# Token tower: attention, eight-expert layer, state-space layer, routed top-two experts

A Trainium2 kernel in raw Bass, and a series of changes to it. Each change is traced through the code, then its result is given.

The kernel takes eight sequences of 1024 tokens through embedding, attention, an eight-expert layer, a state-space layer and a top-two router over 64 experts. The scalar, tensor and vector engines each have their own stream of `unit` calls: unit 0 is peeled, three loop trips run two units each, and two more units are peeled at the end, so that one unit does the front of sequence `q` beside the back of `prev`. Most SBUF buffers of a sequence and the two `outp` PSUM banks are chosen by the parity of the sequence, while the four `wide` and two `trp` banks are shared. Order between engines comes from semaphores, and in the units the methods of `Group` derive most thresholds from the sequence number; `step` on the vector engine waits for the instruction it is given before the next. Each half of the tokens is then routed in blocks of 128 rows through the chosen experts, and the gated results are added to `h_all`.

## The inputs

The reference program's inputs, by name, type and shape:

~~~text
x: int32 [8, 1024]
L0_tok_emb1: float32 [128, 64]
L0_tok_emb2: float32 [128, 64]
L0_tok_W: float32 [64, 128]
L0_tok_b: float32 [64]
L0_ffn_W1: float32 [64, 256]
L0_ffn_b1: float32 [256]
L0_ffn_Wg: float32 [256, 8]
L0_ffn_bg: float32 [8]
L0_ffn_Wd: float32 [8, 256, 64]
L0_ffn_bd: float32 [8, 64]
L1_attn_w1: float32 [128, 64]
L1_attn_b1: float32 [128]
L1_attn_wd: float32 [128, 1, 5]
L1_attn_bd: float32 [128]
L1_attn_gamma: float32 [128]
L1_attn_beta: float32 [128]
L1_attn_rmean: float32 [128]
L1_attn_rvar: float32 [128]
L1_attn_A: float32 [128]
L1_attn_Bm: float32 [128, 8]
L1_attn_Cm: float32 [128, 8]
L1_attn_Dv: float32 [128]
L1_attn_w2: float32 [64, 128]
L1_attn_b2: float32 [64]
L1_ffn_Wr: float32 [64, 64]
L1_ffn_br: float32 [64]
L1_ffn_W1: float32 [64, 64, 128]
L1_ffn_b1: float32 [64, 128]
L1_ffn_W2: float32 [64, 128, 64]
L1_ffn_b2: float32 [64, 64]
~~~

## The kernel

This version passes the check below. Parts that the changes do not touch are left out, as marked.

~~~python
from contextlib import ExitStack
import concourse.bass as bass
from concourse import mybir
ALU = mybir.AluOpType
ACT = mybir.ActivationFunctionType
AX = mybir.AxisListType.X
F32 = mybir.dt.float32
BF16 = mybir.dt.bfloat16
F16 = mybir.dt.float16
I32 = mybir.dt.int32
U32 = mybir.dt.uint32
P = 128
D = 64
SEQS, SEQ = 8, 1024
T = SEQ // P
HALVES = 2
TH = SEQS * T // HALVES
VOCAB = 128
HID = 256
CH = HID // P
E8 = 8
TAPS = 5
STATE = 8
EX = 64
HID2 = 128
TOP = 2
LN_EPS = 1e-5
BN_EPS = 1e-5
BLOCKS = TH * P * TOP // P + EX
GROUP = 4
GROUPS = BLOCKS // GROUP
SLOTS = BLOCKS * P
W65 = D + 1
PARTS = 3
EX_BITS = 6
STAGE_E = 16
RSQRT_SEED = 0x5F3759DF
def lm_tower(nc, a, out):
    ctx = ExitStack()
    with ctx:
        def sb(name, shape, dt=F32):
            return ctx.enter_context(nc.sbuf_tensor(name, shape, dt))
        def sem(name):
            return ctx.enter_context(nc.semaphore(name))
        idx_dram = nc.dram_tensor("idx_dram", [2, SEQS * SEQ], BF16)
        xs_dram = [nc.dram_tensor(f"xs_dram{h}", [SLOTS, 2 * D], F16) for h in range(HALVES)]
        ys_dram = [nc.dram_tensor(f"ys_dram{h}", [SLOTS, D], F32) for h in range(HALVES)]
# ... lines 48 to 108 left out
        def early(rows_, cols, dt=F32):
            v = gst[0:rows_, used[0] // (EX * (TH + 1) // 2), used[0] % (EX * (TH + 1) // 2):][:, 0:cols]
            used[0] += cols
            return v if dt == F32 else v.bitcast(dt)
# ... lines 113 to 151 left out
        wide = [ctx.enter_context(nc.psum_tensor(f"wide{i}", [P, 512], F32)) for i in range(4)]
        trp = [ctx.enter_context(nc.psum_tensor(f"trp{i}", [P, 512], F32)) for i in range(2)]
        outp = [ctx.enter_context(nc.psum_tensor(f"outp{i}", [P, 512], F32)) for i in range(2)]
        ids_loaded = sem("ids_loaded")
        w_loaded = sem("w_loaded")
        bd_loaded = sem("bd_loaded")
        moe_loaded = sem("moe_loaded")
        consts = sem("consts")
        seg_done = sem("seg_done")
        bd_zero = sem("bd_zero")
        zero_ready = sem("zero_ready")
        zero_stored = sem("zero_stored")
        ids_ready = sem("ids_ready")
        idx_stored = sem("idx_stored")
        idx_loaded = [sem(f"idx_loaded{s}") for s in range(2)]
        setup_t = sem("setup_t")
        setup_c = sem("setup_c")
        table_mm = sem("table_mm")
        table_ready = sem("table_ready")
        bn_var = sem("bn_var")
        bn_rstd = sem("bn_rstd")
        decay_ready = sem("decay_ready")
        setup_done = sem("setup_done")
        LN = ("attention", "experts8", "ssm", "router")
        hot_ready, ctx_done = sem("hot_ready"), sem("ctx_done")
        xn_ready = [sem(f"xn_ready_{name}") for name in LN]
        tr_ready = [sem(f"tr_ready_{name}") for name in LN]
        xt_ready = [sem(f"xt_ready_{name}") for name in LN]
        fd_ready, selp_ready, d_done = sem("fd_ready"), sem("selp_ready"), sem("d_done")
        conv_done, scan_done = sem("conv_done"), sem("scan_done")
        tok_mm, s_ready, pv_done = sem("tok_mm"), sem("s_ready"), sem("pv_done")
        h_ready, flog_ready, d_ready = sem("h_ready"), sem("flog_ready"), sem("d_ready")
        selt_mm, bd_ready, u_ready = sem("selt_mm"), sem("bd_ready"), sem("u_ready")
        mout_ready, rlog_ready = sem("mout_ready"), sem("rlog_ready")
        tanh_done, exp_done = sem("tanh_done"), sem("exp_done")
        gelu_done, fexp_done, selt_done = sem("gelu_done"), sem("fexp_done"), sem("selt_done")
        silu1_done, silu2_done, xn_saved = sem("silu1_done"), sem("silu2_done"), sem("xn_saved")
        dve_step, waits_passed = sem("dve_step"), sem("waits_passed")
        picks_ready, place_mm, cnt_mm, cnt_ready = sem("picks_ready"), sem("place_mm"), sem("cnt_mm"), sem("cnt_ready")
        eb_ready, expert_mm, expert_ready, rows_ready = sem("eb_ready"), sem("expert_mm"), sem("expert_ready"), sem("rows_ready")
        gdiff_ready, gexp_done = sem("gdiff_ready"), sem("gexp_done")
        scattered = [sem(f"scattered{k}") for k in range(HALVES)]
        gathered = [sem(f"gathered{k}") for k in range(HALVES * TH // T)]
# ... lines 195 to 200 left out
        N_SETUP_LOADS = 27
        TURNED = (3, 1, 1, 1)
        SJ = 2 * T
        LAST = SEQS - 1
        UNIT_LOOPS = SEQS // 2 - 1
        def row(v):
            return v.rearrange("(a n) -> a n", a=1)
        def bcast_rows(v, n):
            return row(v).to_broadcast([n, v.shape[0]])
        class Group:
            def __init__(self, i, n):
                self.i, self.n = i, n
            def __add__(self, k):
                return self.n + k if self.i is None else 2 * self.i + (self.n + k)
            def count(self, per, k):
                return self.n * per + k if self.i is None else self.i * (2 * per) + (self.n * per + k)
            def of_parity(self):
                return self.n // 2 + 1 if self.i is None else self.i + (self.n // 2 + 1)
            def tiles(self):
                return slice(self.n * T, (self.n + 1) * T) if self.i is None else bass.ds(self.i * (2 * T) + self.n * T, T)
            def before(self):
                return Group(self.i, self.n - 1)
            def after(self):
                return Group(self.i, self.n + 1)
        def parity(g):
            return g.n % 2
        def turn_bank(stage, k):
            return (k % 2, 0, 1, 1)[stage]
        SSM_AT = 5
        ZEROS = SLOTS * D // P // (TH * D)
        def experts(eng, half, g):
            at = slice(g.n, g.n + 1) if g.i is None else bass.ds(g.i * 2 + g.n, 1)
            packed = eng.value_load(expert[half][0:1, at])
            return packed, unpacked(eng, packed)
        def unpacked(eng, packed):
            return [eng.snap((packed >> (EX_BITS * j)) & (EX - 1)) for j in range(GROUP)]
        def pipeline(eng, *steps):
            ahead = len(steps) - 1
# ... lines 239 to 251 left out
        def alone(eng):
            eng.sem_inc(waits_passed, 1)
        block = ctx.enter_context(nc.Block())
        @block.sync
        def _(sp):
# ... lines 257 to 271 left out
            for dst, src in loads:
                sp.dma_start(dst, src).then_inc(w_loaded, 16)
            for c in range(CH):
                sp.dma_start(ffn_b1[:, c:c + 1], a["L0_ffn_b1"].rearrange("(c p a) -> c p a", p=P, a=1)[c]).then_inc(bd_loaded, 16)
                sp.dma_start(ffn_wd[:, c, :, :], a["L0_ffn_Wd"][:, c * P:(c + 1) * P, :].rearrange("e p d -> p e d")).then_inc(bd_loaded, 16)
            sp.wait_ge(bd_zero, 1)
            for t in range(T):
                sp.dma_start(ffn_bd[t * E8:(t + 1) * E8, t, :], a["L0_ffn_bd"]).then_inc(bd_loaded, 16)
            sp.wait_ge(ids_ready, 1)
            for k in range(2):
                sp.dma_start(idx_dram[k, :].rearrange("(t p) -> t p", p=P), ids_b[:, k, :]).then_inc(idx_stored, 16)
            sp.wait_ge(idx_stored, 32)
            def load_idx(n):
                sp.dma_start(idx_row[:, :, n % 2 * SEQ:(n % 2 + 1) * SEQ],
                             idx_dram[:, n * SEQ:(n + 1) * SEQ].rearrange("(a k) n -> a k n", a=1).to_broadcast([P, 2, SEQ])
                             ).then_inc(idx_loaded[n % 2], 16)
            for n in range(2):
                load_idx(n)
            sp.wait_ge(zero_ready, 1)
            zero_cols = TH * D
            per = SLOTS * D // P // zero_cols
            for k in range(HALVES):
                for i in range(per):
                    sp.dma_start(xs_dram[k][:, :].bitcast(F32).rearrange("(p r) d -> p (r d)", p=P)[:, i * zero_cols:(i + 1) * zero_cols],
                                 zeros).then_inc(zero_stored, 16)
            sp.dma_start(moe_w2[:, :, :], a["L1_ffn_W2"].rearrange("e k n -> k e n")).then_inc(moe_loaded, 16)
            for c in range(EX // STAGE_E):
                if c:
                    sp.wait_ge(w1_split, c)
                w = a["L1_ffn_W1"][c * STAGE_E:(c + 1) * STAGE_E].rearrange("e k n -> k e n")
                for k in range(2):
# ... lines 303 to 309 left out
            for half in range(HALVES):
# ... lines 311 to 316 left out
                def load(i, u):
                    sp.dma_start(xb[:, u, :, :].rearrange("p j d -> p (j d)"),
                                 src[bass.ds(2 * i + u, 1)].rearrange("a p n -> p (a n)")).then_inc(xb_loaded[u], 16)
                def store(i, u, back=0):
                    sp.wait_ge(yb_ready, 2 * i + (half * GROUPS + u + 3 - 2 * back))
                    sp.dma_start(dst[bass.ds(2 * i + (u - 2 * back), 1)].rearrange("a p n -> p (a n)"),
                                 yb[:, u, :, :].rearrange("p j d -> p (j d)")).then_inc(yb_stored[u], 16)
# ... lines 324 to 345 left out
        def _(pool):
            pool.memset(ident[:, :], 0.0).then_inc(consts, 1)
            pool.memset(before[:, :], 1.0).then_inc(consts, 1)
            pool.memset(ones[:, :], 1.0).then_inc(consts, 1)
            pool.wait_ge(consts, 3)
# ... lines 351 to 354 left out
            pool.iota(iota_p[:, :], [[0, 1]], base=0, channel_multiplier=1,
                      allow_small_or_imprecise_dtypes=True).then_inc(consts, 1)
            pool.iota(iota_e[:, :], [[1, EX]], base=0, channel_multiplier=0,
                      allow_small_or_imprecise_dtypes=True).then_inc(consts, 1)
            pool.iota(rank_e8[:, :], [[-1, E8]], base=E8, channel_multiplier=0,
                      allow_small_or_imprecise_dtypes=True).then_inc(consts, 1)
            pool.wait_ge(consts, 8)
            pool.tensor_copy(ident16[:, :], ident[:, :]).then_inc(consts, 1)
# ... lines 363 to 365 left out
            for c in range(EX // STAGE_E):
                pool.wait_ge(w1_loaded, 32 * (c + 1))
                for part in range(PARTS):
                    dst = moe_w1[:, part, c * STAGE_E:(c + 1) * STAGE_E, :].rearrange("p e n -> p (e n)")
                    pool.tensor_copy(dst, moe_w1f).then_inc(split_step, 1)
                    at += 1
                    pool.wait_ge(split_step, at)
                    if part < PARTS - 1:
                        pool.tensor_tensor(moe_w1f, moe_w1f, dst, ALU.subtract).then_inc(split_step, 1)
                        at += 1
                        pool.wait_ge(split_step, at)
                pool.sem_inc(w1_split, 1)
            for half in range(HALVES):
# ... lines 379 to 400 left out
        def _(act):
# ... lines 402 to 408 left out
            def evacuate(q, stage):
                s = parity(q)
                for k, dst in enumerate((xt, xt_high, xt_low)[0:TURNED[stage]]):
                    act.wait_ge(tr_ready[stage], q.count(TURNED[stage], k + 1))
                    act.activation(dst[s][:, :], trp[turn_bank(stage, k)][:, :].bitcast(F16), ACT.Copy).then_inc(xt_ready[stage], 1)
            def tanh(q):
                s = parity(q)
                act.wait_ge(tok_mm, q + 1)
                act.activation(h[s][:, :, :].rearrange("p t d -> p (t d)"), outp[s][:, :], ACT.Tanh).then_inc(tanh_done, 1)
            def exponentials(q, first, last, earlier=True):
                for i in range(first, last):
                    act.wait_ge(s_ready, q.count(SJ, i + 1))
                    if i >= 4 or earlier:
                        act.wait_ge(pv_done, q.count(SJ, i - 3))
                    act.activation(ering[:, i % 4, :], wide[i % 4][:, :], ACT.Exp, scale=D ** -0.5).then_inc(exp_done, 1)
            def gelu(q):
                for c in range(CH):
                    for g in range(2):
                        b = c * 2 + g
                        act.wait_ge(h_ready, q.count(4, b + 1))
                        act.activation(ht[:, parity(q), c, g * 512:(g + 1) * 512], wide[b][:, :], ACT.Gelu,
                                       bias=ffn_b1[:, c:c + 1]).then_inc(gelu_done, 1)
            def gate_exp(q):
                s = parity(q)
                act.wait_ge(fd_ready, q + 1)
                act.activation(fe[s][:, :, :], fd[s][:, :, :], ACT.Exp).then_inc(fexp_done, 1)
            def selection(q):
                s = parity(q)
                act.wait_ge(selt_mm, q + 1)
                act.activation(selt[s][:, :], outp[s][0:T * E8, 64:64 + P], ACT.Copy).then_inc(selt_done, 1)
            def silu1(q):
                for g in range(2):
                    act.wait_ge(u_ready, q.count(2, g + 1))
                    act.activation(up[:, parity(q), pad + g * 512:pad + (g + 1) * 512], trp[g][:, :], ACT.Silu,
                                   bias=ssm_col[:, 0:1]).then_inc(silu1_done, 1)
            def silu2(q):
                s = parity(q)
                act.wait_ge(conv_done, q + 1)
                act.activation(ysilu[s], yconv[s], ACT.Silu, bias=ssm_bn[:, 1:2], scale=ssm_bn[:, 0:1]).then_inc(silu2_done, 1)
            def save_rows(q):
                act.activation(xn_all[:, q.tiles(), :], xs[parity(q)][:, :, 1:3, :].rearrange("p t k d -> p t (k d)"),
                               ACT.Copy).then_inc(xn_saved, 1)
            def unit(q, front=True, back=True, pre=True):
                prev = q.before()
                if front:
                    evacuate(q, 0)
                    exponentials(q, 0, SSM_AT + 3, earlier=back)
                if back:
                    evacuate(prev, 2)
                    silu1(prev)
                if front:
                    exponentials(q, SSM_AT + 3, 2 * T, earlier=back)
                if back:
                    silu2(prev)
                if front:
                    evacuate(q, 1)
                    gelu(q)
                    gate_exp(q)
                if back:
                    evacuate(prev, 3)
                    save_rows(prev)
                if pre:
                    tanh(q.after())
                if front:
                    selection(q)
            def route(half):
                for k in range(4):
                    act.wait_ge(cnt_mm, 4 * half + k + 1)
                    bank = (trp + outp)[k]
                    act.activation(cnt[:, 16 * k:16 * (k + 1), 1:TH + 1],
                                   bank[:, :].rearrange("p (e t) -> p e t", t=TH), ACT.Copy).then_inc(cnt_ready, 1)
                act.wait_ge(gdiff_ready, half + 1)
                act.activation(gates[:, half * TH:(half + 1) * TH, 2], gates[:, half * TH:(half + 1) * TH, 2],
                               ACT.Exp).then_inc(gexp_done, 1)
            act.wait_ge(setup_done, 1)
            act.wait_ge(bd_loaded, 16 * (2 * CH + T))
            tanh(Group(None, 0))
            unit(Group(None, 0), back=False)
# ... lines 487 to 495 left out
                def turned(g):
                    u = parity(g)
                    act.wait_ge(xbt_mm, g + (half * GROUPS + 1))
                    act.activation(xbt[:, u, :], trp[u][:, 0:GROUP * P // 2].bitcast(F16), ACT.Copy).then_inc(xbt_ready, 1)
                def hidden(g):
                    u = parity(g)
                    _, es = experts(act, half, g)
                    act.wait_ge(hb_mm, g + (half * GROUPS + 1))
                    for j, e in enumerate(es):
                        last = act.activation(hbt[:, u, j * P:(j + 1) * P], wide[u][:, j * P:(j + 1) * P], ACT.Relu,
                                              bias=moe_b1[:, bass.ds(e, 1)])
                    last.then_inc(hb_ready, 1)
                pipeline(act, turned, hidden)
        @block.tensor
        def _(pe):
# ... lines 511 to 518 left out
            for k in range(2):
                pe.matmul(outp[k][:, 0:D], emb_t[k * D:(k + 1) * D, :], tok_wt[k * D:(k + 1) * D, :],
                          start=True, stop=True).then_inc(table_mm, 1)
            pe.wait_ge(table_ready, 1)
            pe.wait_ge(setup_c, 4)
            pe.wait_ge(setup_done, 1)
            pe.wait_ge(bd_loaded, 16 * (2 * CH + T))
            def transposes(q, stage, after_ssm=True):
                pe.wait_ge(xn_ready[stage], q + 1)
                if stage == 1 and after_ssm:
                    pe.wait_ge(silu1_done, q.count(2, 0))
                for k in range(TURNED[stage]):
                    if k == 2:
                        pe.wait_ge(xt_ready[stage], q.count(TURNED[stage], 1))
                    alone(pe)
                    for t in range(T):
                        first = (1, 0, 2)[k]
                        rows_ = xs[parity(q)][:, t, first:first + 2, :].rearrange("p k d -> p (k d)")
                        last = pe.transpose(trp[turn_bank(stage, k)][:, :].bitcast(F16)[:, t * P:(t + 1) * P], rows_, ident16[:, :])
                    last.then_inc(tr_ready[stage], 1)
            def xt_there(q, stage):
                pe.wait_ge(xt_ready[stage], q.count(TURNED[stage], TURNED[stage]))
            def by_parts(out_, weights, moving, weights_move=False):
                for part in range(PARTS):
                    w = weights(part)
                    last = pe.matmul(out_, moving if weights_move else w, w if weights_move else moving,
                                     start=(part == 0), stop=(part == PARTS - 1))
                return last
            def embedding(q):
                s = parity(q)
                pe.wait_ge(hot_ready, q + 1)
                for t in range(T):
                    for k in range(2):
                        for part in range(3):
                            last = pe.matmul(outp[s][:, t * D:(t + 1) * D], hot[s][:, k, t * P:(t + 1) * P],
                                             table_parts[:, part, k, :], start=(k + part == 0), stop=(k + part == 3))
                last.then_inc(tok_mm, 1)
            def scores(q, i, earlier):
                s = parity(q)
                if i >= 4:
                    pe.wait_ge(exp_done, q.count(SJ, i - 3))
                elif earlier:
                    pe.wait_ge(d_done, q.count(T, i - 3))
                m, g = i % T, i // T
                pe.matmul(wide[i % 4][:, :], xt[s][:, m * P:(m + 1) * P], xt_high[s][:, g * 512:(g + 1) * 512],
                          start=True, stop=False)
                pe.matmul(wide[i % 4][:, :], xt[s][:, m * P:(m + 1) * P], xt_low[s][:, g * 512:(g + 1) * 512],
                          start=False, stop=True).then_inc(s_ready, 1)
            def weighted(q, i):
                s = parity(q)
                m, g = i % T, i // T
                pe.wait_ge(exp_done, q.count(SJ, i + 1))
                if m == 0 and g == 1:
                    pe.wait_ge(ctx_done, q.count(2, 1))
                for n in range(4):
                    last = pe.matmul(outp[s][:, n * W65:(n + 1) * W65], ering[:, i % 4, n * P:(n + 1) * P],
                                     xn[s][:, m, :], start=(m == 0 and n == 0), stop=(m == T - 1),
                                     skip_group_check=True)
                last.then_inc(pv_done, 1)
            def attention(q, earlier, beside):
                lag = 2
                for i in range(SJ + lag):
                    if i < SJ:
                        scores(q, i, earlier)
                    if i >= lag:
                        weighted(q, i - lag)
                        beside(i - lag)
            def hidden_layer(q, after_ssm):
                s = parity(q)
                transposes(q, 1, after_ssm)
                xt_there(q, 1)
                for c in range(CH):
                    for g in range(2):
                        by_parts(wide[c * 2 + g][:, :], lambda part: ffn_w1[:, part, c * P:(c + 1) * P],
                                 xt[s][:, g * 512:(g + 1) * 512]).then_inc(h_ready, 1)
                pe.wait_ge(gelu_done, q.count(4, 4))
                for t in range(T):
                    for c in range(CH):
                        last = pe.matmul(outp[s][:, t * E8:(t + 1) * E8], ht[:, s, c, t * P:(t + 1) * P],
                                         ffn_wg[:, c, :], start=(c == 0), stop=(c == CH - 1))
                last.then_inc(flog_ready, 1)
            def expert_layer(q, tiles):
                for t in tiles:
                    if t >= 4:
                        pe.wait_ge(d_done, q.count(T, t - 3))
                    for c in range(CH):
                        last = pe.matmul(wide[t % 4][:, :], ht[:, parity(q), c, t * P:(t + 1) * P],
                                         ffn_wd[:, c, :, :].rearrange("p e d -> p (e d)"), start=(c == 0), stop=(c == CH - 1))
                    last.then_inc(d_ready, 1)
            def selection_turned(q):
                s = parity(q)
                pe.wait_ge(selp_ready, q + 1)
                alone(pe)
                pe.transpose(outp[s][0:T * E8, 64:64 + P], selp[s][:, :, :].rearrange("p t e -> p (t e)"), ident[:, :]).then_inc(selt_mm, 1)
            def expert_biases(q):
                s = parity(q)
                pe.wait_ge(selt_done, q + 1)
                pe.matmul(outp[s][:, :], selt[s][:, :], ffn_bd[:, :, :].rearrange("p t d -> p (t d)"),
                          start=True, stop=True).then_inc(bd_ready, 1)
            def ssm_in(q):
                transposes(q, 2)
                xt_there(q, 2)
                for g in range(2):
                    by_parts(trp[g][:, :], lambda part: ssm_w1t[:, part, :],
                             xt[parity(q)][:, g * 512:(g + 1) * 512]).then_inc(u_ready, 1)
            def ssm_out(q):
                s = parity(q)
                pe.wait_ge(scan_done, q + 1)
                for t in range(T):
                    pe.matmul(outp[s][:, t * D:(t + 1) * D], gst[:, s, t * P:(t + 1) * P], ssm_w2bc[:, :],
                              start=True, stop=False)
                    last = pe.matmul(outp[s][:, t * D:(t + 1) * D], ysilu[s][:, t * P:(t + 1) * P], ssm_w2d[:, :],
                                     start=False, stop=True)
                last.then_inc(mout_ready, 1)
            def router(q):
                s = parity(q)
                transposes(q, 3)
                xt_there(q, 3)
                for t in range(T):
                    last = by_parts(outp[s][:, t * EX:(t + 1) * EX], lambda part: moe_wr[:, part, :],
                                    xt[s][:, t * P:(t + 1) * P], weights_move=True)
                last.then_inc(rlog_ready, 1)
            def unit(q, front=True, back=True, pre=True):
                prev = q.before()
                if front:
                    transposes(q, 0)
                    xt_there(q, 0)
                    attention(q, back, lambda i: ssm_in(prev) if back and i == SSM_AT else None)
                elif back:
                    ssm_in(prev)
                if back:
                    ssm_out(prev)
                if front:
                    hidden_layer(q, back)
                    expert_layer(q, range(2))
                if back:
                    router(prev)
                if front:
                    expert_layer(q, range(2, 4))
                if pre:
                    embedding(q.after())
                if front:
                    expert_layer(q, range(4, T))
                    selection_turned(q)
                    expert_biases(q)
            def route(half):
                pe.wait_ge(picks_ready, half + 1)
                for k in range(4):
                    pe.matmul((trp + outp)[k][:, :], ones[:, :],
                              picks[:, :, 16 * k:16 * (k + 1)].rearrange("p t e -> p e t"),
                              start=True, stop=True).then_inc(cnt_mm, 1)
                for k in range(4):
                    pe.matmul(wide[k][:, :], before[:, :], picks[:, 8 * k:8 * (k + 1), :].rearrange("p t e -> p (t e)"),
                              start=True, stop=True).then_inc(place_mm, 1)
                pe.wait_ge(eb_ready, half + 1)
                pe.matmul(outp[0][0:1, 0:BLOCKS], eb[:, :], ident[:, 0:BLOCKS], start=True, stop=True).then_inc(expert_mm, 1)
            embedding(Group(None, 0))
            unit(Group(None, 0), back=False)
# ... lines 677 to 685 left out
            pe.wait_ge(moe_loaded, 16)
            pe.wait_ge(w1_split, EX // STAGE_E)
            even_group = pe.alloc_register("even_group")
            odd_group = [None]
# ... lines 690 to 714 left out
                def down_projection(g):
                    u = parity(g)
                    es = odd_group[0] if u else unpacked(pe, pe.snap(even_group))
                    pe.wait_ge(hb_ready, g + (before_ + 1))
                    pe.wait_ge(yb_ready, g + (before_ + 1))
                    for j, e in enumerate(es):
                        last = pe.matmul(outp[u][:, j * D:(j + 1) * D], hbt[:, u, j * P:(j + 1) * P],
                                         moe_w2[:, bass.ds(e, 1), :].rearrange("p a n -> p (a n)"), start=True, stop=True)
                    last.then_inc(yb_mm, 1)
                pipeline(pe, turn, up_projection, down_projection)
        @block.vector
        def _(dve):
            at = [0]
            base = [None]
            def step(ins):
                at[0] += 1
                ins.then_inc(dve_step, 1)
                dve.wait_ge(dve_step, at[0] if base[0] is None else base[0] + at[0])
            def looped(n, per, body):
                start = at[0]
                with dve.Fori(0, n) as it:
                    base[0] = it * per
                    body(it)
                    base[0] = None
                assert at[0] - start == per, at[0] - start
                at[0] = start + n * per
# ... lines 741 to 781 left out
            dve.wait_ge(decay_ready, 1)
            dve.wait_ge(consts, 9)
            dve.sem_inc(setup_done, 2)
            def bc(ap, shape):
                return ap.to_broadcast(shape)
            SH = [P, T, D]
            def layernorm(src, s):
                alone(dve)
                step(dve.tensor_reduce(stat[:, 0, :], src, AX, ALU.add))
                step(dve.tensor_scalar(stat[:, 0, :], stat[:, 0, :], 1.0 / D, None, ALU.mult))
                step(dve.tensor_tensor(xc[:, :, :], src, bc(stat[:, 0, :].unsqueeze(2), SH), ALU.subtract))
                step(dve.tensor_tensor(xn[s][:, :, 0:D], xc[:, :, :], xc[:, :, :], ALU.mult))
                step(dve.tensor_reduce(stat[:, 1, :], xn[s][:, :, 0:D], AX, ALU.add))
                step(dve.tensor_scalar(stat[:, 1, :], stat[:, 1, :], 1.0 / D, LN_EPS, ALU.mult, ALU.add))
                step(dve.tensor_scalar(stat_i[:, :], stat[:, 1, :].bitcast(I32), 1, None, ALU.arith_shift_right))
                step(dve.tensor_scalar(stat[:, 2, :].bitcast(I32), stat_i[:, :], -1.0, float(RSQRT_SEED), ALU.mult, ALU.add))
                for _ in range(3):
                    step(dve.scalar_tensor_tensor(stat[:, 3, :], stat[:, 2, :], -0.5, stat[:, 2, :], ALU.mult, ALU.mult))
                    step(dve.tensor_tensor(stat[:, 3, :], stat[:, 3, :], stat[:, 1, :], ALU.mult))
                    step(dve.scalar_tensor_tensor(stat[:, 2, :], stat[:, 3, :], 1.5, stat[:, 2, :], ALU.add, ALU.mult))
                step(dve.tensor_tensor(xn[s][:, :, 0:D], xc[:, :, :], bc(stat[:, 2, :].unsqueeze(2), SH), ALU.mult))
            def split(stage, s):
                step(dve.tensor_copy(xs[s][:, :, 1, :], xn[s][:, :, 0:D]))
                step(dve.tensor_tensor(xs[s][:, :, 2, :], xn[s][:, :, 0:D], xs[s][:, :, 1, :], ALU.subtract))
                if stage == 0:
                    step(dve.tensor_copy(xs[s][:, :, 0, :], xs[s][:, :, 1, :]))
                    step(dve.tensor_copy(xs[s][:, :, 3, :], xs[s][:, :, 2, :]))
                dve.sem_inc(xn_ready[stage], 1)
            def context(q, g):
                s = parity(q)
                dve.wait_ge(pv_done, q.count(SJ, (g + 1) * T))
                o = outp[s][:, 0:4 * W65].rearrange("p (t d) -> p t d", d=W65)
                step(dve.reciprocal(stat[:, 4, 0:4], o[:, :, D]))
                step(dve.tensor_tensor(xc[:, 0:4, :], o[:, :, 0:D], bc(stat[:, 4, 0:4].unsqueeze(2), [P, 4, D]), ALU.mult))
                dve.sem_inc(ctx_done, 1)
                step(dve.tensor_tensor(h[s][:, 4 * g:4 * g + 4, :], h[s][:, 4 * g:4 * g + 4, :], xc[:, 0:4, :], ALU.add))
            G = [P, T, E8]
            def expert_gate(q):
                s = parity(q)
                dve.wait_ge(flog_ready, q + 1)
                lo = outp[s][:, 0:T * E8].rearrange("p (t e) -> p t e", e=E8)
                step(dve.tensor_tensor(gate[:, 0, :, :], lo, bc(ffn_bg[:, :].unsqueeze(1), G), ALU.add))
                step(dve.tensor_reduce(gate1[:, 0, :], gate[:, 0, :, :], AX, ALU.max))
                step(dve.tensor_tensor(fd[s][:, :, :], gate[:, 0, :, :], bc(gate1[:, 0, :].unsqueeze(2), G), ALU.subtract))
                dve.sem_inc(fd_ready, 1)
                step(dve.tensor_scalar(gate[:, 1, :, :], fd[s][:, :, :], 0.0, None, ALU.is_equal))
                step(dve.tensor_tensor(gate[:, 1, :, :], gate[:, 1, :, :], bc(rank_e8[:, :].unsqueeze(1), G), ALU.mult))
                step(dve.tensor_reduce(gate1[:, 1, :], gate[:, 1, :, :], AX, ALU.max))
                step(dve.tensor_tensor(gate[:, 2, :, :], gate[:, 1, :, :], bc(gate1[:, 1, :].unsqueeze(2), G), ALU.is_equal))
                dve.wait_ge(fexp_done, q + 1)
                step(dve.tensor_reduce(gate1[:, 2, :], fe[s][:, :, :], AX, ALU.add))
                step(dve.reciprocal(gate1[:, 3, :], gate1[:, 2, :]))
                step(dve.tensor_tensor(selp[s][:, :, :], gate[:, 2, :, :], bc(gate1[:, 3, :].unsqueeze(2), G), ALU.mult))
                dve.sem_inc(selp_ready, 1)
            def select(q, tiles):
                s = parity(q)
                for t in tiles:
                    dve.wait_ge(d_ready, q.count(T, t + 1))
                    step(dve.tensor_tensor(dtmp[s][:, t % 2, :, :], wide[t % 4][:, :].rearrange("p (e d) -> p e d", d=D),
                                           bc(selp[s][:, t, :].unsqueeze(2), [P, E8, D]), ALU.mult))
                    dve.sem_inc(d_done, 1)
                    step(dve.tensor_reduce(acc[:, t, :], dtmp[s][:, t % 2, :, :].rearrange("p e d -> p d e"), AX, ALU.add))
            def add_experts(q):
                s = parity(q)
                step(dve.tensor_tensor(h[s][:, :, :], h[s][:, :, :], acc[:, :, :], ALU.add))
                dve.wait_ge(bd_ready, q + 1)
                step(dve.tensor_tensor(h[s][:, :, :], outp[s][:, :].rearrange("p (t d) -> p t d", d=D), h[s][:, :, :], ALU.add))
            def convolution(q):
                s = parity(q)
                dve.wait_ge(silu1_done, q.count(2, 2))
                step(dve.tensor_scalar(yconv[s], up[:, s, 0:SEQ], ssm_taps[:, 0:1], None, ALU.mult))
                for k in range(1, TAPS):
                    step(dve.scalar_tensor_tensor(yconv[s], up[:, s, k:k + SEQ], ssm_taps[:, k:k + 1], yconv[s], ALU.mult, ALU.add))
                dve.sem_inc(conv_done, 1)
            def scan(q):
                s = parity(q)
                dve.wait_ge(silu2_done, q + 1)
                step(dve.tensor_tensor_scan(gst[:, s, 0:SEQ], bc(ssm_bn[:, 2:3], [P, SEQ]), ysilu[s], 0.0, ALU.mult, ALU.add))
                dve.sem_inc(scan_done, 1)
            def add_ssm(q):
                s = parity(q)
                dve.wait_ge(mout_ready, q + 1)
                step(dve.tensor_tensor(h[s][:, :, :], outp[s][:, :].rearrange("p (t d) -> p t d", d=D), h[s][:, :, :], ALU.add))
                step(dve.tensor_tensor(h_all[:, q.tiles(), :], h[s][:, :, :], bc(ssm_b2[:, :].unsqueeze(1), SH), ALU.add))
                layernorm(h_all[:, q.tiles(), :], s)
                split(3, s)
            def top_two(q):
                s = parity(q)
                dve.wait_ge(rlog_ready, q + 1)
                step(dve.tensor_tensor(lg[s][:, :, :], outp[s][:, :].rearrange("p (t e) -> p t e", e=EX),
                                       bc(moe_br[:, :].unsqueeze(1), [P, T, EX]), ALU.add))
                alone(dve)
                for t in range(T):
                    last = dve.max(v8[s][:, t, :], lg[s][:, t, :])
                step(last)
                alone(dve)
                for t in range(T):
                    last = dve.max_index(i8[s][:, t, :], v8[s][:, t, :], lg[s][:, t, :])
                step(last)
                step(dve.tensor_copy(top_val[:, q.tiles(), :], v8[s][:, :, 0:TOP]))
                step(dve.tensor_copy(top_idx[:, q.tiles(), :], i8[s][:, :, 0:TOP]))
            def one_hot(q):
                s = parity(q)
                dve.wait_ge(idx_loaded[s], q.of_parity() * 16)
                step(dve.tensor_scalar(hot[s][:, :, :], idx_row[:, :, s * SEQ:(s + 1) * SEQ], iota_p[:, 0:1], None, ALU.is_equal))
                dve.sem_inc(hot_ready, 1)
            def first_rows(q):
                s = parity(q)
                dve.wait_ge(tanh_done, q + 1)
                layernorm(h[s][:, :, :], s)
                split(0, s)
            def unit(q, front=True, back=True, pre=True):
                prev, s = q.before(), parity(q)
                if back:
                    layernorm(h[1 - s][:, :, :], 1 - s)
                    split(2, 1 - s)
                if front:
                    context(q, 0)
                if back:
                    convolution(prev)
                    scan(prev)
                if front:
                    context(q, 1)
                    layernorm(h[s][:, :, :], s)
                    split(1, s)
                if back:
                    add_ssm(prev)
                if front:
                    expert_gate(q)
                    select(q, range(2))
                if back:
                    top_two(prev)
                if pre:
                    one_hot(q.after())
                if front:
                    select(q, range(2, 4))
                if pre:
                    first_rows(q.after())
                if front:
                    select(q, range(4, T))
                    add_experts(q)
            def route(half):
                tiles = slice(half * TH, (half + 1) * TH)
                OH = [P, TH, EX]
                for k in range(TOP):
# ... lines 927 to 969 left out
                for j in range(GROUP - 2, -1, -1):
                    dst = of_block[:, :, GROUP - 1] if j else expert[half][:, :]
                    step(dve.scalar_tensor_tensor(dst, of_block[:, :, GROUP - 1], float(EX), of_block[:, :, j], ALU.mult, ALU.add))
                dve.sem_inc(expert_ready, 1)
            dve.wait_ge(bd_loaded, 16 * (2 * CH + T))
            for s in range(2):
                step(dve.memset(up[:, s, 0:pad], 0.0))
                step(dve.memset(up[:, s, pad + SEQ:2 * pad + SEQ], 0.0))
            one_hot(Group(None, 0))
            first_rows(Group(None, 0))
            unit(Group(None, 0), back=False)
            dve.wait_ge(w1_split, EX // STAGE_E)
            def two_units(i):
                unit(Group(i, 1))
                unit(Group(i, 2))
            looped(UNIT_LOOPS, DVE_MAIN, two_units)
            route(0)
            for s in range(2):
                step(dve.memset(up[:, s, 0:pad], 0.0))
                step(dve.memset(up[:, s, pad + SEQ:2 * pad + SEQ], 0.0))
            unit(Group(None, LAST), pre=False)
            unit(Group(None, SEQS), front=False, pre=False)
            route(1)
# ... lines 993 to 997 left out
                def results(g):
                    u = parity(g)
                    _, es = experts(dve, half, g)
                    dve.wait_ge(yb_mm, g + (half * GROUPS + 1))
                    dve.wait_ge(yb_stored[u], 16 * g.i + 16 * (half * GROUPS // 2 + 1))
                    for j, e in enumerate(es):
                        last = dve.tensor_tensor(yb[:, u, j, :], outp[u][:, j * D:(j + 1) * D],
                                                 moe_b2[:, bass.ds(e, 1), :].rearrange("p a n -> p (a n)"), ALU.add)
                    last.then_inc(yb_ready, 1)
                pipeline(dve, results)
            for g in range(SEQS):
                half, t0 = g * T // TH, g * T % TH
                tiles = slice(g * T, (g + 1) * T)
                dve.wait_ge(gathered[g], 16 * TOP * T)
                for k in range(TOP):
                    y = yg[half][:, k, t0:t0 + T, :]
                    step(dve.tensor_tensor(y, y, bc(gates[:, tiles, k].unsqueeze(2), SH), ALU.mult))
                    step(dve.tensor_tensor(h_all[:, tiles, :], h_all[:, tiles, :], y, ALU.add))
                dve.sem_inc(out_ready, 1)
DVE_MAIN = 260
def kernel(**inputs):
    import numpy as _np
    import concourse.bacc as _bacc
    from concourse import mybir as _mybir
    from concourse.bass_utils import run_bass_kernel_spmd as _run
    nc = _bacc.Bacc("TRN2", target_bir_lowering=False, num_devices=1)
    arrays, handles = {}, {}
    for name, v in inputs.items():
        v = _np.ascontiguousarray(v)
        arrays[f"in_{name}"] = v
        handles[name] = nc.dram_tensor(f"in_{name}", v.shape, _mybir.dt.from_np(v.dtype), kind="ExternalInput").ap()
    result = nc.dram_tensor("out_0", (SEQS, SEQ, D), F32, kind="ExternalOutput").ap()
    lm_tower(nc, handles, result)
    r = _run(nc, [arrays], core_ids=[0])
    return r.results[0]["out_0"]
~~~

## The check

Each version is built for the chip and then run in the instruction-level simulator with its race detector on. The run must end, and the outputs must be finite and agree with the reference within bounds. A version can fail by a data race (a PSUM bank conflict among them), a semaphore race, a deadlock, NaN or inf, wrong values, a read of memory that it has not written, or a refusal by the build. The simulator fills memory that was never written with NaN and refuses most reads of bytes that still belong to an earlier tile.

## Change 1, to the kernel above

This one passes the check and is taken as given; some later changes start from it.

~~~diff
--- before.py
+++ after.py
@@ -182,6 +182,7 @@
         tok_mm, s_ready, pv_done = sem("tok_mm"), sem("s_ready"), sem("pv_done")
         h_ready, flog_ready, d_ready = sem("h_ready"), sem("flog_ready"), sem("d_ready")
         selt_mm, bd_ready, u_ready = sem("selt_mm"), sem("bd_ready"), sem("u_ready")
+        logits_read = sem("logits_read")
         mout_ready, rlog_ready = sem("mout_ready"), sem("rlog_ready")
         tanh_done, exp_done = sem("tanh_done"), sem("exp_done")
         gelu_done, fexp_done, selt_done = sem("gelu_done"), sem("fexp_done"), sem("selt_done")
@@ -595,8 +596,11 @@
                 for t in range(T):
                     for c in range(CH):
                         last = pe.matmul(outp[s][:, t * E8:(t + 1) * E8], ht[:, s, c, t * P:(t + 1) * P],
-                                         ffn_wg[:, c, :], start=(c == 0), stop=(c == CH - 1))
-                last.then_inc(flog_ready, 1)
+                                         ffn_wg[:, c, :], start=(c == 0), stop=(c == CH - 1), skip_group_check=True)
+                    if t == T - 1:
+                        last.then_inc(flog_ready, 1)
+                    if t % 2 == 1:
+                        expert_layer(q, [t // 2])
             def expert_layer(q, tiles):
                 for t in tiles:
                     if t >= 4:
@@ -650,12 +654,11 @@
                     ssm_out(prev)
                 if front:
                     hidden_layer(q, back)
-                    expert_layer(q, range(2))
                 if back:
                     router(prev)
-                if front:
-                    expert_layer(q, range(2, 4))
                 if pre:
+                    if back:
+                        pe.wait_ge(logits_read, prev + 1)
                     embedding(q.after())
                 if front:
                     expert_layer(q, range(4, T))
@@ -788,8 +791,7 @@
             def layernorm(src, s):
                 alone(dve)
                 step(dve.tensor_reduce(stat[:, 0, :], src, AX, ALU.add))
-                step(dve.tensor_scalar(stat[:, 0, :], stat[:, 0, :], 1.0 / D, None, ALU.mult))
-                step(dve.tensor_tensor(xc[:, :, :], src, bc(stat[:, 0, :].unsqueeze(2), SH), ALU.subtract))
+                step(dve.scalar_tensor_tensor(xc[:, :, :], bc(stat[:, 0, :].unsqueeze(2), SH), -1.0 / D, src, ALU.mult, ALU.add))
                 step(dve.tensor_tensor(xn[s][:, :, 0:D], xc[:, :, :], xc[:, :, :], ALU.mult))
                 step(dve.tensor_reduce(stat[:, 1, :], xn[s][:, :, 0:D], AX, ALU.add))
                 step(dve.tensor_scalar(stat[:, 1, :], stat[:, 1, :], 1.0 / D, LN_EPS, ALU.mult, ALU.add))
@@ -861,6 +863,8 @@
             def add_ssm(q):
                 s = parity(q)
                 dve.wait_ge(mout_ready, q + 1)
+                if q.i is not None:
+                    dve.wait_ge(w1_split, EX // STAGE_E)
                 step(dve.tensor_tensor(h[s][:, :, :], outp[s][:, :].rearrange("p (t d) -> p t d", d=D), h[s][:, :, :], ALU.add))
                 step(dve.tensor_tensor(h_all[:, q.tiles(), :], h[s][:, :, :], bc(ssm_b2[:, :].unsqueeze(1), SH), ALU.add))
                 layernorm(h_all[:, q.tiles(), :], s)
@@ -870,6 +874,7 @@
                 dve.wait_ge(rlog_ready, q + 1)
                 step(dve.tensor_tensor(lg[s][:, :, :], outp[s][:, :].rearrange("p (t e) -> p t e", e=EX),
                                        bc(moe_br[:, :].unsqueeze(1), [P, T, EX]), ALU.add))
+                dve.sem_inc(logits_read, 1)
                 alone(dve)
                 for t in range(T):
                     last = dve.max(v8[s][:, t, :], lg[s][:, t, :])
@@ -906,13 +911,13 @@
                     split(1, s)
                 if back:
                     add_ssm(prev)
+                if pre:
+                    one_hot(q.after())
                 if front:
                     expert_gate(q)
                     select(q, range(2))
                 if back:
                     top_two(prev)
-                if pre:
-                    one_hot(q.after())
                 if front:
                     select(q, range(2, 4))
                 if pre:
@@ -978,7 +983,6 @@
             one_hot(Group(None, 0))
             first_rows(Group(None, 0))
             unit(Group(None, 0), back=False)
-            dve.wait_ge(w1_split, EX // STAGE_E)
             def two_units(i):
                 unit(Group(i, 1))
                 unit(Group(i, 2))
@@ -1014,7 +1018,7 @@
                     step(dve.tensor_tensor(y, y, bc(gates[:, tiles, k].unsqueeze(2), SH), ALU.mult))
                     step(dve.tensor_tensor(h_all[:, tiles, :], h_all[:, tiles, :], y, ALU.add))
                 dve.sem_inc(out_ready, 1)
-DVE_MAIN = 260
+DVE_MAIN = 252
 def kernel(**inputs):
     import numpy as _np
     import concourse.bacc as _bacc
~~~

## Change 2, to the kernel above

~~~diff
--- before.py
+++ after.py
@@ -163,7 +163,7 @@
         zero_stored = sem("zero_stored")
         ids_ready = sem("ids_ready")
         idx_stored = sem("idx_stored")
-        idx_loaded = [sem(f"idx_loaded{s}") for s in range(2)]
+        idx_loaded = sem("idx_loaded")
         setup_t = sem("setup_t")
         setup_c = sem("setup_c")
         table_mm = sem("table_mm")
@@ -284,7 +284,7 @@
             def load_idx(n):
                 sp.dma_start(idx_row[:, :, n % 2 * SEQ:(n % 2 + 1) * SEQ],
                              idx_dram[:, n * SEQ:(n + 1) * SEQ].rearrange("(a k) n -> a k n", a=1).to_broadcast([P, 2, SEQ])
-                             ).then_inc(idx_loaded[n % 2], 16)
+                             ).then_inc(idx_loaded, 16)
             for n in range(2):
                 load_idx(n)
             sp.wait_ge(zero_ready, 1)
@@ -882,7 +882,7 @@
                 step(dve.tensor_copy(top_idx[:, q.tiles(), :], i8[s][:, :, 0:TOP]))
             def one_hot(q):
                 s = parity(q)
-                dve.wait_ge(idx_loaded[s], q.of_parity() * 16)
+                dve.wait_ge(idx_loaded, q.count(16, 16))
                 step(dve.tensor_scalar(hot[s][:, :, :], idx_row[:, :, s * SEQ:(s + 1) * SEQ], iota_p[:, 0:1], None, ALU.is_equal))
                 dve.sem_inc(hot_ready, 1)
             def first_rows(q):
~~~

The change replaces the two per-parity `idx_loaded` semaphores with one, and `one_hot` waits on it for `q.count(16, 16)`. Two things are to be checked: whether `idx_loaded` reaching that value means that every part of the load into the half of `idx_row` being read has landed, and whether `q.count(16, 16)` equals the increments due by that sequence in peeled and looped units.

`for n in range(2):` issues `load_idx(0)` and `load_idx(1)` on the sync engine with no wait between them, and both end in `.then_inc(idx_loaded, 16)`. Each writes its own half of `idx_row` over 128 partitions. `one_hot(Group(None, 0))` waits for `q.count(16, 16)`, which is 0 * 16 + 16 = 16, and reads the first half.

The Trainium skill, "DMA: Bandwidth & Descriptors", states that the 16 is made of single increments from engines that finish independently, and that two DMAs in flight on one semaphore can fill each other's count. Eight engines that have posted for both loads already make 16, while the other eight still owe their part of load 0. The wait can then pass, and `tensor_scalar` reads partitions that have not landed.

For sequence 2i + n the wait asks for 32i + 16n + 16, which is 16 per load up to that sequence, peeled or looped. The total is right, but 16 does not tell which load supplied it, so the wait is a semaphore race.

Verdict: it fails with a semaphore race.

Result: the version failed with a semaphore race.

~~~text
SemaphoreRace: DVE (I-4864) waits for semaphore $111 idx_loaded >= 16, which can be met by SP (I-97) (incremented it to 16) and also by SP (I-98) (incremented it to 32): on hardware the wait may pass after either.
~~~

## Change 3, on top of change 1

This one passes the check and is taken as given; some later changes start from it.

~~~diff
--- before.py
+++ after.py
@@ -227,7 +227,7 @@
             return g.n % 2
         def turn_bank(stage, k):
             return (k % 2, 0, 1, 1)[stage]
-        SSM_AT = 5
+        SSM_AT = 7
         ZEROS = SLOTS * D // P // (TH * D)
         def experts(eng, half, g):
             at = slice(g.n, g.n + 1) if g.i is None else bass.ds(g.i * 2 + g.n, 1)
@@ -464,10 +464,11 @@
                 if front:
                     evacuate(q, 1)
                     gelu(q)
-                    gate_exp(q)
                 if back:
                     evacuate(prev, 3)
                     save_rows(prev)
+                if front:
+                    gate_exp(q)
                 if pre:
                     tanh(q.after())
                 if front:
@@ -584,9 +585,9 @@
                     if i >= lag:
                         weighted(q, i - lag)
                         beside(i - lag)
-            def hidden_layer(q, after_ssm):
-                s = parity(q)
-                transposes(q, 1, after_ssm)
+            def hidden_layer(q, back):
+                s = parity(q)
+                transposes(q, 1, back)
                 xt_there(q, 1)
                 for c in range(CH):
                     for g in range(2):
@@ -601,6 +602,8 @@
                         last.then_inc(flog_ready, 1)
                     if t % 2 == 1:
                         expert_layer(q, [t // 2])
+                    if t == 3 and back:
+                        router(q.before())
             def expert_layer(q, tiles):
                 for t in tiles:
                     if t >= 4:
@@ -654,7 +657,7 @@
                     ssm_out(prev)
                 if front:
                     hidden_layer(q, back)
-                if back:
+                elif back:
                     router(prev)
                 if pre:
                     if back:
@@ -864,7 +867,8 @@
                 s = parity(q)
                 dve.wait_ge(mout_ready, q + 1)
                 if q.i is not None:
-                    dve.wait_ge(w1_split, EX // STAGE_E)
+                    done = EX // STAGE_E * (2 * PARTS - 1)
+                    dve.wait_ge(split_step, q.i * (done // 2 - 1) + (done - 2 * (done // 2 - 1)))
                 step(dve.tensor_tensor(h[s][:, :, :], outp[s][:, :].rearrange("p (t d) -> p t d", d=D), h[s][:, :, :], ALU.add))
                 step(dve.tensor_tensor(h_all[:, q.tiles(), :], h[s][:, :, :], bc(ssm_b2[:, :].unsqueeze(1), SH), ALU.add))
                 layernorm(h_all[:, q.tiles(), :], s)
@@ -911,13 +915,13 @@
                     split(1, s)
                 if back:
                     add_ssm(prev)
-                if pre:
-                    one_hot(q.after())
                 if front:
                     expert_gate(q)
                     select(q, range(2))
                 if back:
                     top_two(prev)
+                if pre:
+                    one_hot(q.after())
                 if front:
                     select(q, range(2, 4))
                 if pre:
~~~

## Change 4, on top of change 3

~~~diff
--- before.py
+++ after.py
@@ -908,22 +908,22 @@
                     context(q, 0)
                 if back:
                     convolution(prev)
+                if front:
+                    context(q, 1)
+                if back:
                     scan(prev)
                 if front:
-                    context(q, 1)
                     layernorm(h[s][:, :, :], s)
                     split(1, s)
                 if back:
                     add_ssm(prev)
-                if front:
-                    expert_gate(q)
-                    select(q, range(2))
+                if pre:
+                    one_hot(q.after())
                 if back:
                     top_two(prev)
-                if pre:
-                    one_hot(q.after())
-                if front:
-                    select(q, range(2, 4))
+                if front:
+                    expert_gate(q)
+                    select(q, range(4))
                 if pre:
                     first_rows(q.after())
                 if front:
~~~

The change reorders the vector engine's `unit`: `context(q, 1)` precedes `scan`, and `one_hot` and `top_two` precede `expert_gate` and a single `select` of four tiles. Two things are to be checked: whether `pv_done` reaches the count for `context(q, 1)` without `scan(prev)` having run, and whether `rlog_ready` reaches the count for `top_two(prev)` without anything from `expert_gate(q)` or `select`.

`context(q, 1)` waits for `q.count(SJ, (g + 1) * T)`, all 16 `weighted` steps of `q`. They need 16 exponentials and, at step 8, `ctx_done` from the earlier `context(q, 0)`. On the scalar engine exponentials 10 to 15 stand behind `evacuate(prev, 2)` and `silu1(prev)`, which `ssm_in(prev)` feeds from `split(2, 1 - s)`; `silu2(prev)` comes after them. The tensor engine meets `scan_done` only in `ssm_out(prev)`, after `attention`. So `pv_done` gets there without `scan(prev)`.

In the version it starts from, `router(q.before())` follows gate tile 3. Of the `expert_layer` tiles of `q` only 0 and 1 precede it, and they skip the `d_done` wait because `t >= 4` is false. `router` needs `xn_ready[3]` from `add_ssm(prev)` and `xt_ready[3]` from `evacuate(prev, 3)`, which stands before `gate_exp(q)`. Nothing in that chain comes from `expert_gate(q)` or `select`.

Afterwards tiles 0 to 3 sit in four separate `wide` banks, and `expert_layer` tile 4 still waits for `d_done`, so the single `select` of four finds its products intact.

Verdict: it passes the check.

Result: the version passed the check.

## Change 5, on top of change 1

~~~diff
--- before.py
+++ after.py
@@ -227,7 +227,7 @@
             return g.n % 2
         def turn_bank(stage, k):
             return (k % 2, 0, 1, 1)[stage]
-        SSM_AT = 5
+        SSM_AT = 7
         ZEROS = SLOTS * D // P // (TH * D)
         def experts(eng, half, g):
             at = slice(g.n, g.n + 1) if g.i is None else bass.ds(g.i * 2 + g.n, 1)
~~~

The change raises `SSM_AT` from 5 to 7, so `ssm_in(prev)` and the matching split of `exponentials` fall two steps later in attention. Two things are to be checked: whether `exponentials(q, 0, SSM_AT + 3)` needs only scores that the tensor engine issues before `ssm_in`, and whether `silu1_done` reaches the count for `convolution` without needing a later step of the vector engine.

`attention` calls `scores(q, i, earlier)`, then `weighted(q, i - lag)` and `beside(i - lag)`, with `lag = 2`. At 7, `ssm_in(prev)` therefore follows `scores` 9 and `weighted` 7. `exponentials(q, 0, SSM_AT + 3, earlier=back)` covers steps 0 to 9: its last `s_ready` wait asks for 10 scores of `q`, its last `pv_done` wait for 6 weighted steps. Ten scores and eight weighted steps are issued before `ssm_in`, so the scalar engine reaches `evacuate(prev, 2)`, which `xt_there(q, 2)` awaits inside `ssm_in`.

`convolution(prev)` waits for two `silu1_done` increments of `prev`. `silu1` needs `u_ready` from `ssm_in`, and `ssm_in` needs `xn_ready[2]` from `split(2, 1 - s)`, at the head of the vector engine's unit. Between that split and `convolution` stands only `context(q, 0)`, which awaits weighted steps 0 to 7, all issued before `ssm_in`. The first `ctx_done` wait is in `weighted` 8, on the next pass. No step behind `convolution` enters the chain, so it cannot close on itself.

Verdict: it passes the check.

Result: the version passed the check.

## Change 6, on top of change 3

~~~diff
--- before.py
+++ after.py
@@ -464,6 +464,7 @@
                 if front:
                     evacuate(q, 1)
                     gelu(q)
+                    gate_exp(q)
                 if back:
                     evacuate(prev, 3)
                     save_rows(prev)
@@ -908,22 +909,22 @@
                     context(q, 0)
                 if back:
                     convolution(prev)
+                if front:
+                    context(q, 1)
+                if back:
                     scan(prev)
                 if front:
-                    context(q, 1)
                     layernorm(h[s][:, :, :], s)
                     split(1, s)
                 if back:
                     add_ssm(prev)
-                if front:
-                    expert_gate(q)
-                    select(q, range(2))
+                if pre:
+                    one_hot(q.after())
                 if back:
                     top_two(prev)
-                if pre:
-                    one_hot(q.after())
-                if front:
-                    select(q, range(2, 4))
+                if front:
+                    expert_gate(q)
+                    select(q, range(4))
                 if pre:
                     first_rows(q.after())
                 if front:
~~~

The change adds a `gate_exp(q)` call before `evacuate(prev, 3)` and reorders the vector engine's `unit` so that `top_two` precedes `expert_gate`. Two things are to be checked: whether `fd_ready` can reach the count that this `gate_exp(q)` awaits before `evacuate(prev, 3)` runs, and whether `fexp_done` rises by exactly one per unit, as the wait in `expert_gate` assumes.

In `unit(Group(None, 0), back=False)` nothing of `prev` runs, so `expert_gate(q)` waits only for `flog_ready` before its `dve.sem_inc(fd_ready, 1)`, which brings the awaited 1. In looped units the wait closes a circle. `fd_ready` comes from `expert_gate(q)`, behind `top_two(prev)`; that awaits `rlog_ready` from `router`; `router` awaits `xt_ready[3]` from `evacuate(prev, 3)`, which now stands behind `gate_exp(q)`. That is a deadlock, but unit 0 runs earlier.

The `gate_exp(q)` after `save_rows(prev)` is still present, so each front unit would raise `fexp_done` by 2, while `expert_gate` waits for `q + 1`. In unit 0 the two calls are adjacent on the scalar engine. Both wait for `fd_ready` of 1, and both write `fe[0]`. The second wait is met by the same increment as the first, so it says nothing about the first write having finished.

The two writes to `fe[0]` are unordered, a data race met before the circle. Both carry equal values, so either order of this pair leaves the same bytes in `fe[0]`.

Verdict: it fails with a data race.

Result: the version failed with a data race.

~~~text
RaceCondition: Single-core race (core 0)
WRITE(fe0) without proper synchronization with prior op WRITE(fe0) which is Activation instruction #31, but this WRITE is only synchronized with Activation instructions through #30.
Prior Instruction I-1196 : ACT Activation wait:S[fd_ready]>=1 out=[dt.float32@fe0_set:[[64, 128], [1, 64]]] in=[dt.float32@fd0_set:[[64, 128], [1, 64]], 0, 1, 0] func=ActivationFunctionType.Exp  update:S[fexp_done]++1
Current Instruction I-1198 : ACT Activation wait:S[fd_ready]>=1 out=[dt.float32@fe0_set:[[64, 128], [1, 64]]] in=[dt.float32@fd0_set:[[64, 128], [1, 64]], 0, 1, 0] func=ActivationFunctionType.Exp  update:S[fexp_done]++1
~~~
